# A change to a kernel

A Trainium2 kernel in raw Bass. Each change is traced through the code before it is run; then its result is given, and at the end why.

## The inputs

From the reference program:

~~~python
kernel_name = 'mk_vit_tower_d1_tok_img768_r4_1faef9'
~~~

The reference program's inputs, by name, type and shape:

~~~text
x: float32 [64, 12, 224, 224]
L0_tok_channel_weights: float32 [12, 192]
L0_attn_Wq: float32 [192, 192]
L0_attn_bq: float32 [192]
L0_attn_Wk: float32 [192, 192]
L0_attn_bk: float32 [192]
L0_attn_Wv: float32 [192, 192]
L0_attn_bv: float32 [192]
L0_ffn_w_router: float32 [4, 192]
L0_ffn_gamma1: float32 [192]
L0_ffn_beta1: float32 [192]
L0_ffn_w1: float32 [1344, 192]
L0_ffn_b1: float32 [1344]
L0_ffn_w2: float32 [384, 960]
L0_ffn_b2: float32 [384]
~~~

## The kernel

This version passes the check below. Parts that the changes do not touch are left out, as marked.

~~~python
from contextlib import ExitStack
import numpy as np
import concourse.bass as bass
from concourse import mybir
ALU = mybir.AluOpType
ACT = mybir.ActivationFunctionType
AX = mybir.AxisListType
F32 = mybir.dt.float32
F16 = mybir.dt.float16
C, SIDE, PATCH = 12, 224, 16
GRID = SIDE // PATCH
T = GRID * GRID
HT = T // 2
D = 192
DC = D // 2
E = 4
CAP = T // 2
H, DH = 12, 16
HID = 4 * D
F1 = HID + 3 * D
NF = HID // 128
Z = 2 * C + 1
ZS = Z + 1
U = E * ZS
GRP = 8
QUAD = 4
PAIR = 2
TILES = 3
PLANES = PAIR * C // TILES
PP = PLANES * GRID
XROW = PATCH * SIDE
NX = 3
NSTACK = 3
KS = 96
MISC = 4
ONE = 1
# ... lines 37 to 45 stand in the diff
for _name, _w in (("ident", 128), ("plane", TILES * PAIR * C), ("mask8", 128), ("one13", 128),
                  ("mask4", 4 * 32 + 4 * 5), ("col8", GRP), ("col4", QUAD), ("rep25", 128), ("rep13", 128),
                  ("rep12", 24), ("mask2", 24), ("emask", 2 * E), ("last", U), ("rowsel", GRID), ("half", 16)):
    CONST[_name] = (_at, _w)
    _at += _w
NCONST = _at
def constants():
    c = np.zeros((128, NCONST), np.float32)
    def put(name, a):
        a = np.asarray(a, np.float32)
        at, w = CONST[name]
        c[: a.shape[0], at:at + w] = a.reshape(a.shape[0], w)
    p, q = np.arange(128)[:, None], np.arange(128)[None, :]
    put("ident", p == q)
    plane = np.zeros((PP, TILES, PAIR * C))
    for t in range(TILES):
        for r in range(PP):
            plane[r, t, t * PLANES + r // GRID] = 1
    put("plane", plane)
    put("mask8", p // 16 == q // 16)
    put("one13", (p == q) & (p % 16 == 13))
    j = np.arange(148)[None, :]
    put("mask4", np.where(j < 128, p // 32 == j // 32, p // 32 == (j - 128) // 5))
    put("col8", p // 16 == np.arange(GRP)[None, :])
    put("col4", p // 32 == np.arange(QUAD)[None, :])
    put("rep25", (q % 32 == p)[:Z])
    put("rep13", (q % 16 == p)[:13])
    k = np.arange(24)
    put("rep12", (k[None, :] % 12 == np.arange(12)[:, None]))
    put("mask2", k[None, :] // 12 == k[:, None] // 12)
    d = np.arange(DC)[:, None, None] + DC * np.arange(2)[None, :, None]
    put("emask", d < (D >> (E - 1 - np.arange(E)))[None, None, :])
    put("last", (np.arange(U) % ZS == Z)[None, :])
    put("rowsel", p[:PP] % GRID == np.arange(GRID)[None, :])
    put("half", np.full((128, 16), -0.5))
    return c
PIECES = GRID // 2
ROUNDS = -(-CAP // 8)
AHEAD = 3
SETUP_TILES = 3
FC2 = 6
MIX_LAG = 5
def pooling(dg, m, at, more=True, turn=1.2, behind=3.5):
    ops = []
    for t in range(TILES):
        for p in range(PIECES):
            slot = at[PIECES * t + p]
            ops.append((slot, ("pool", dg, m, t, p)))
        ops.append((slot + 1, ("own_row", dg, m, t)))
        if more or TILES * m + t + NX < TILES * GRP // PAIR:
            ops.append((slot + 2, ("fetch", dg, m, t)))
    ops += [(slot + behind, ("planes", dg, m)), (slot + behind + turn, ("tok", dg, m))]
    return ops
def steadily(start, pace):
    return [start + pace * k for k in range(TILES * PIECES)]
def cost(table, ops):
    return sum(table.get(op[0], 0) for op in ops if op[0] != "fc2" or table is TENSOR or op[3] == FC2 - 1)
def evenly(plan, count, first, end, quiet=(0, 0)):
    room = [0 if quiet[0] <= k < quiet[1] else max(cost(TENSOR, plan[k]) - cost(VECTOR, plan[k]), 0.05)
            for k in range(first, end)]
    upto = np.concatenate([[0], np.cumsum(room)])
    want = (np.arange(count) + 0.5) / count * upto[-1]
    where = np.searchsorted(upto, want, side="right") - 1
    return [first + int(k) for k in where]
def rounds(plan, dg, at):
    credit, r = 0, 0
    while r < ROUNDS:
        credit = min(credit + cost(TENSOR, plan[at]) - cost(VECTOR, plan[at]), 2)
        if credit > 0:
            plan[at].append(("choose", dg, r))
            credit -= VECTOR["choose"]
            r += 1
        at += 1
    return at
def routing(dg, at):
    ops = [(at, ("take", dg)), (at + 1, ("norm1_scale", dg)), (at + 3.5, ("norm1", dg)),
           (at + 4.5, ("norm1_turn", dg)), (at + 5.5, ("norm1_key", dg)), (at + 6.5, ("own_image", dg, 0, 0))]
    at += 7.5
    for i in range(GRP):
        if i + 1 < GRP:
            ops.append((at + 1.2 * i, ("own_image", dg, i + 1, 0)))
        ops.append((at + 1.2 * i, ("first_max", dg, i)))
    at += 1.2 * GRP
    ops += [(at, ("shift1", dg)), (at + 1, ("shift1_turn", dg)), (at + 2, ("shift1_key", dg)),
            (at + 3, ("own_image", dg, 0, 1))]
    at += 4
    for i in range(GRP):
        slot = at + i + i // QUAD
        if i + 1 < GRP:
            ops.append((slot, ("own_image", dg, i + 1, 1)))
        ops.append((slot, ("first_exp", dg, i)))
    for q in range(GRP // QUAD):
        for k, name in enumerate(("first_mix", "stream", "stream_turn", "stream_norm")):
            ops.append((at + (QUAD + 1) * (q + 1) - 0.5 + (k + 0.3 if k else 0), (name, dg, q)))
    at += 14
    ops += [(at, ("gate_scale", dg)), (at + 2, ("gate_logits", dg)), (at + 5, ("gates", dg)),
            (at + 7, ("gate_rows", dg)), (at + 7.5, ("weigh", dg))]
    at += 8
    return ops, at
def choosing(dg, at):
    return [(at, ("chosen", dg)), (at + 0.5, ("spread", dg))]
def turning(dg, at):
    ops = [(at, ("turn_u", dg, 0)), (at + 0.5, ("turn_u", dg, 1)), (at + 1, ("project", dg, 0)), (at + 1.7, ("stack", dg, 0))]
    return ops + [(at + 1 + 0.5 * i, ("turn_u", dg, i)) for i in range(2, GRP)]
def in_slots(ops):
    return [(int(np.floor(slot)), op) for slot, op in sorted(ops, key=lambda o: o[0])]
def in_order(ops):
    return [op for _, op in sorted(ops, key=lambda o: o[0])]
def prologue():
    front = []
    pieces = TILES * PIECES
    for m in range(GRP // PAIR):
        for slot, op in pooling(0, m, steadily(pieces * m, 1), True, 1.2 if m == GRP // PAIR - 1 else 7, 2.2):
            if op[0] not in ("pool", "fetch") or (op[0] == "pool" and TILES * m + op[3] >= SETUP_TILES) \
                    or (op[0] == "fetch" and TILES * m + op[3] >= SETUP_TILES):
                front.append((slot, op))
    end = pieces * GRP // PAIR + 3
    first, at = routing(0, end)
    front += first + [(at + 0.5 * r, ("choose", 0, r)) for r in range(ROUNDS)]
    front += [(end + 34.5, ("fuse", 0, 0)), (at - 4.5, ("fuse", 0, 1)), (at + 0.2, ("fuse", 0, 2))]
    front += choosing(0, at + 0.5 * ROUNDS + 1)
    front += pooling(1, 0, steadily(end + 9, 0.95))
# ... lines 168 to 173 stand in the diff
    return sum(plan, [])
def opening(dg, tail):
    plan = []
    last = GRP - 1
    for i in range(GRP):
        ops = []
        plan.append(ops)
        if i == 5:
            ops.append(("gate8", dg))
        if i == 0:
            ops += [("project", dg, 1), ("stack", dg, 1)]
        if i == 3:
            ops.append(("project", dg, 2))
        ops.append(("hidden", dg, i))
        if tail:
            if i == 0:
                ops.append(("mix", dg - 1, last, H // QUAD - 1))
            if i == 1:
                ops += [("norm_turn", dg - 1, last, half) for half in range(2)]
            if i == 2:
                ops.append(("norm_back", dg - 1, last))
            if 2 <= i < 2 + FC2 // 2:
                ops += [("fc2", dg - 1, last, k) for k in range(2 * (i - 2), 2 * (i - 2) + 2)]
        if i == 1:
            ops.append(("values", dg, 0))
        if 1 <= i < 7:
            ops += [("peak", dg, 0, h) for h in range(2 * (i - 1), 2 * (i - 1) + 2)]
        if i == 5:
            ops.append(("shift", dg, 0, 0))
    ops.append(("shift", dg, 0, 1))
    return plan
RESIDUAL = {(0, 5): 0, (0, 8): 1, (1, 5): 2, (1, 8): 3, (2, 5): 4, (2, 8): 5, (3, 11): 6, (4, 2): 7}
TAKE = 25
VECTOR = {"peak": 0.52, "choose": 1.05, "first_max": 0.52, "take": 0.9, "norm1_scale": 0.9, "norm1": 0.8, "shift1": 1,
          "stream": 0.9, "stream_norm": 1.2, "gate_scale": 0.2, "gate_logits": 1.8, "gates": 2, "gate_rows": 0.4,
          "weigh": 0.6, "chosen": 0.3, "spread": 2.2, "project": 1.3, "norm_turn": 0.65, "fc2": 0.75, "gate8": 1.2, "tok": 0.25}
TENSOR = {"peak": 0.35, "score": 0.35, "mix": 0.65, "fc2": 0.89, "hidden": 2, "project": 1.33, "values": 0.66,
          "residual": 0.66, "norm_turn": 0.4, "norm_back": 0.34, "shift": 0.2, "turn_u": 0.18, "planes": 1, "tok": 0.15,
          "first_max": 0.66, "first_exp": 0.66, "first_mix": 0.7, "stream": 0.25, "stream_turn": 0.2,
          "stream_norm": 0.5, "norm1_turn": 0.2, "norm1_key": 0.35, "shift1_turn": 0.2, "shift1_key": 0.35}
def body(pool_next, with_next):
    plan = []
    for i in range(GRP):
        fill = [[] for h in range(H)]
        if i:
            fill[2] = [("shift", 0, i, 1)] + fill[2]
            for half in range(2):
                fill[2 + half] = [("norm_turn", 0, i - 1, half)] + fill[2 + half]
            fill[5] = [("norm_back", 0, i - 1)] + fill[5]
            for k in range(FC2):
                fill[4 + k] = [("fc2", 0, i - 1, k)] + fill[4 + k]
        for h in range(H):
            if (i, h) in RESIDUAL:
                fill[h] = fill[h] + [("residual", 0, RESIDUAL[i, h])]
        if i + 1 < GRP:
            fill[8] = [("shift", 0, i + 1, 0)] + fill[8]
            fill[11] = [("values", 0, i + 1)] + fill[11]
        if i + 2 < GRP:
            fill[3 if i else 0].append(("stack", 0, i + 2))
        if i + 3 < GRP:
            fill[10] = [("project", 0, i + 3)] + fill[10]
        for h in range(H):
            ops = []
            plan.append(ops)
            if i + 1 < GRP:
                ops.append(("peak", 0, i + 1, h))
            ops.append(("score", 0, i, h))
            ops += fill[h]
            if h in (MIX_LAG, QUAD + MIX_LAG):
                ops.append(("mix", 0, i, h // QUAD - 1))
            if i and h == MIX_LAG - 4:
                ops.append(("mix", 0, i - 1, H // QUAD - 1))
    if not with_next:
        plan.append([("mix", 0, GRP - 1, H // QUAD - 1)])
        plan.append([("norm_turn", 0, GRP - 1, half) for half in range(2)])
        plan.append([("norm_back", 0, GRP - 1)])
        plan.append([("fc2", 0, GRP - 1, k) for k in range(FC2)])
        return sum(plan, [])
    plan += opening(1, True)
    front, at = routing(1, TAKE)
    for slot, op in in_slots(front):
        plan[slot].append(op)
    quiet = (int(at), H * GRP)
    at = rounds(plan, 1, int(at))
    for slot, op in in_slots(choosing(1, at + 1) + turning(1, at + 4)):
        plan[slot].append(op)
    pieces = TILES * PIECES
    at = evenly(plan, pieces * (GRP // PAIR - AHEAD), 0, TAKE - 4)
    front = []
    for m in range(AHEAD, GRP // PAIR):
        front += pooling(1, m, at[pieces * (m - AHEAD):], pool_next)
    if pool_next:
        at = evenly(plan, pieces * AHEAD, TAKE + 1, len(plan) - 3, quiet)
        for m in range(AHEAD):
            front += pooling(2, m, at[pieces * m:])
    for slot, op in in_slots(front):
# ... lines 270 to 289 left out
ONE_BANK = {"planes", "tok", "norm1_turn", "norm1_key", "first_max", "shift1_turn", "shift1_key", "first_exp",
            "first_mix", "stream", "stream_turn", "stream_norm", "gate_rows", "chosen", "turn_u", "residual", "values",
            "shift", "norm_turn", "norm_back"}
def plan_ring(ops):
    place, count, closed_at, open_ = {}, [0] * MISC, [-MISC + s for s in range(MISC)], set()
    for n, op in enumerate(ops):
        opens, closes = ring_of(op)
        for key in opens:
            free = [s for s in range(MISC) if s not in open_]
# ... lines 299 to 312 left out
def link_count(op):
    if op[0] == "choose" and op[2] == ROUNDS - 1:
        return 4
    return LINKS.get(op[0], 0)
def bass_vit_tower(nc, x, cw, Wq, bq, Wk, bk, Wv, bv, w_router, gamma, beta, w1, b1, w2, b2, consts, out):
# ... lines 318 to 324 left out
    with ctx:
        def sb(name, shape, dt=F32):
            return ctx.enter_context(nc.sbuf_tensor(name, shape, dt))
        def sem(name):
            return ctx.enter_context(nc.semaphore(name))
# ... lines 330 to 333 left out
        ident = const("ident")
# ... lines 335 to 373 left out
        both = sb("both", [HT, NRES * 2 * D + 2 * GRP * U])
# ... lines 375 to 385 left out
        M = sb("M", [U, F1])
        w2T = sb("w2T", [128, NF + 2, D])
        banks = [ctx.enter_context(nc.psum_tensor(f"bank{b}", [128, 512], F32)) for b in range(8)]
        score_ps = banks[0:2]
        peak_ps = banks[2:4]
        misc_ps = banks[4:8]
# ... lines 392 to 431 left out
        late_full, late_free = sem("late_full"), sem("late_free")
# ... lines 433 to 437 left out
        su_dve, su_pe, su_act, g_zero = sem("su_dve"), sem("su_pe"), sem("su_act"), sem("g_zero")
        bias_in = sem("bias_in")
        misc_full = [sem(f"misc_full{s}") for s in range(MISC)]
        misc_free = [sem(f"misc_free{s}") for s in range(MISC)]
# ... lines 442 to 478 left out
        class At:
            def __init__(self, section, g):
# ... lines 481 to 484 left out
                self.base = [sum(rings[s][1][k] for s in before) for k in range(MISC)]
# ... lines 486 to 493 left out
        def run(eng, steps):
            def walk(section, g):
                at = At(section, g)
                for op in sections[section]:
                    if op[0] in steps:
                        steps[op[0]](at, g + op[1], *op[1:])
                    at.links += link_count(op)
            walk("pro", 0)
            for g in range(NG - 2):
                walk("loop", g)
            walk("pen", NG - 2)
            walk("last", NG - 1)
# ... lines 506 to 522 left out
        for c in range(2):
            for f0 in range(0, 11, 4):
                fs = range(f0, min(f0 + 4, 11))
                end = min(128 * (fs[-1] + 1), F1)
                late_turns.append(([(w1_in[0:min(128, F1 - 128 * f), f, DC * c:DC * c + DC], 128 * (f - f0),
                                min(128, F1 - 128 * f), DC) for f in fs], w1T[:, c, 128 * f0:end]))
# ... lines 529 to 536 left out
        def _(sp):
# ... lines 538 to 540 left out
            for m, w in enumerate((Wq, Wk, Wv)):
                sp.dma_start(wa_in[:, m, :, :], w.rearrange("(o p) d -> p o d", p=DC)).then_inc(w_in, 16)
            sp.dma_start(cw_in[:, :], cw).then_inc(w_in, 16)
            for m, b in enumerate((bq, bk)):
# ... lines 545 to 551 left out
            for m, b in enumerate((gamma, beta)):
# ... lines 553 to 564 left out
            sp.wait_ge(late_free, len(late_turns))
# ... lines 566 to 573 left out
            def stack(at, G_, dg, i):
# ... lines 575 to 577 left out
                if i >= NSTACK:
                    for half in range(2):
                        sp.wait_ge(score_full[half], 6 * (n_ - NSTACK) + 6)
                for blk, (qp, kp) in enumerate(((0, 0), (0, 1), (1, 0))):
                    for m, st, part in ((0, qs, qp), (1, ks, kp)):
                        sp.dma_start(st[DH * blk:DH * blk + DH, s, :, :].rearrange("d (c h) t -> d c (h t)", c=2),
                                     qk_dram[i % 2, m, part].rearrange("c d w -> d c w")) \
                            .then_inc(stack_in[s], 16)
            def shift(at, G_, dg, i, part):
                n_ = G_ * GRP + i
                sp.wait_ge(shift_ready, 2 * n_ + part + 1)
                sp.dma_start(qs[KS:KS + 1, i % NSTACK, 6 * part:6 * part + 6, :],
                             shiftT[:, part, :]).then_inc(shift_in[part], 16)
            def fc2(at, G_, dg, i, k):
                if k == FC2 - 1:
                    n_ = G_ * GRP + i
                    sp.wait_ge(fin_ready, n_ + 1 + ONE)
                    sp.dma_start(out[bass.ds(n_, 1)].rearrange("a (h p) d -> p (a h) d", p=HT),
                                 fin[:, i % 2, :, :]).then_inc(out_done[i % 2], 16)
            run(sp, {"project": project, "stack": stack, "shift": shift, "fc2": fc2})
            for s in range(2):
                sp.wait_ge(out_done[s], 16 * B // 2 + ONE)
        @block.tensor
        def _(pe):
            pe.wait_ge(cst_in, 16)
            pe.wait_ge(w_in, 16 * W_LOADS)
            for n_, (parts, dst) in enumerate(turns):
                if n_ == 4:
                    pe.wait_ge(su_dve, 1)
                if n_ == NT - 1:
                    pe.wait_ge(turn_free, 5)
                    for m in range(2):
                        for c in range(2):
                            for d in range(2):
                                mm = pe.matmul(banks[0][0:DC, 12 * (2 * m + c):12 * (2 * m + c) + 12],
                                               wa_T[:, m, d, DC * c:DC * c + DC], cwcT[:, d, C:2 * C],
                                               start=(d == 0), stop=(d == 1))
                    mm.then_inc(su_pe, 1)
                    for d in range(2):
                        mm = pe.matmul(banks[1][0:Z, 0:D], cwcT[:, d, :], wa_T[:, 2, d, :],
                                       start=(d == 0), stop=(d == 1))
                    mm.then_inc(su_pe, 1)
                    pe.wait_ge(su_dve, 3)
                if n_ >= MISC:
                    pe.wait_ge(turn_free, n_ - MISC + 1)
                for src, at_, r, w in parts:
                    mm = pe.transpose(misc_ps[n_ % MISC][0:w, at_:at_ + r], src, ident[0:r, 0:r])
                mm.then_inc(turn_full, 1)
            pe.wait_ge(turn_free, NT)
            pe.wait_ge(su_act, 1)
            for c in range(2):
                mm = pe.matmul(banks[2][0:13, 0:13], QKp[:, 0, c, :], QKp[:, 1, c, :],
                               start=(c == 0), stop=(c == 1))
            mm.then_inc(su_pe, 1)
            for c in range(2):
                mm = pe.matmul(banks[3][0:Z, 0:Z], GcT[:, c, :], GcT[:, c, :], start=(c == 0), stop=(c == 1))
            mm.then_inc(su_pe, 1)
            for c in range(2):
                mm = pe.matmul(banks[0][0:Z, 64:64 + E], GcT[:, c, :], RT[:, c, :],
                               start=(c == 0), stop=(c == 1))
            mm.then_inc(su_pe, 1)
            pe.wait_ge(su_dve, 4)
            pe.matmul(banks[1][:, 0:128], const("rep13", 13), A_rep[:, :, :].rearrange("p a b -> p (a b)"),
                      start=True, stop=True).then_inc(su_pe, 1)
            pe.matmul(banks[2][:, 128:276], const("rep25", Z), S_rep[:, :], start=True, stop=True) \
                .then_inc(su_pe, 1)
            pe.matmul(banks[3][:, 128:128 + D], const("rep25", Z), Gc, start=True, stop=True) \
                .then_inc(su_pe, 1)
            pe.matmul(banks[0][0:24, 128:152], const("rep12", C), S12[:, :], start=True, stop=True) \
                .then_inc(su_pe, 1)
            pe.wait_ge(su_dve, 6)
            pe.wait_ge(zeroed, 1)
            def ring(at, *key):
                slot, k = at.uses(key)
                pe.wait_ge(misc_free[slot], k)
                return misc_ps[slot], misc_full[slot]
            def fuse(at, G_, dg, part):
                if part < 2:
                    if part == 0:
                        pe.wait_ge(w12_in, 16 * W12_LOADS)
# ... lines 658 to 667 stand in the diff
                for n4, (f, end) in enumerate(M_PARTS):
                    o = banks[n4][0:U, 0:end - f]
                    for c in range(2):
                        pe.matmul(o, L[:, c, :, :].rearrange("p e z -> p (e z)"), w1T[:, c, f:end],
# ... lines 672 to 677 stand in the diff
                for t in range(TILES):
                    mm = pe.matmul(ps[0:PAIR * C, 0:T],
                                   const("plane", PP)[:, PAIR * C * t:PAIR * C * t + PAIR * C],
                                   spread_p[:, t, :, :].rearrange("p a b -> p (a b)"),
                                   start=(t == 0), stop=(t == TILES - 1))
                mm.then_inc(full, 1)
            def tok(at, G_, dg, m):
                ps, full = ring(at, "tok", (dg, m))
                pe.wait_ge(planes_out, 4 * G_ + m + 1)
                for h in range(2):
                    mm = pe.matmul(ps[0:HT, 48 * h:48 * h + 48], planesT[:, HT * h:HT * h + HT], WI[:, :],
                                   start=True, stop=True)
                mm.then_inc(full, 1)
            def turn_x(at, key, ready, n_):
                ps, full = ring(at, *key)
                pe.wait_ge(ready, n_)
                for h in range(2):
                    mm = pe.transpose(ps[:, HT * h:HT * h + HT], x_tok[:, h, :, :], ident[0:HT, 0:HT])
                mm.then_inc(full, 1)
            def norm1_turn(at, G_, dg):
                turn_x(at, ("norm1_turn", (dg,)), a_ready, G_ + 1)
            def norm1_key(at, G_, dg):
                ps, full = ring(at, "norm1_key", (dg,))
                pe.wait_ge(aT_ready, 2 * G_ + 1)
                pe.matmul(ps[:, 0:T], Abd[:, 0, :], aT[:, :], start=True, stop=True).then_inc(full, 1)
            def first_max(at, G_, dg, i):
                ps, full = ring(at, "first_max", (dg, i))
                pe.wait_ge(tm_ready, 2 * GRP * G_ + i + 1)
                for h in range(2):
                    mm = pe.matmul(ps[0:HT, T * h:T * h + T], tm[:, i % 2, HT * h:HT * h + HT], aT[:, :],
                                   start=True, stop=True)
                mm.then_inc(full, 1)
            def shift1_turn(at, G_, dg):
                turn_x(at, ("shift1_turn", (dg,)), x_ready, G_ + 1)
            def shift1_key(at, G_, dg):
                ps, full = ring(at, "shift1_key", (dg,))
                pe.wait_ge(aT_ready, 2 * G_ + 2)
                pe.matmul(ps[:, 0:T], Abd[:, 1, :], xT[:, :], start=True, stop=True).then_inc(full, 1)
            def first_exp(at, G_, dg, i):
                ps, full = ring(at, "first_exp", (dg, i))
                pe.wait_ge(tm_ready, 2 * GRP * G_ + GRP + i + 1)
                for h in range(2):
                    mm = pe.matmul(ps[0:HT, T * h:T * h + T], aT[:, HT * h:HT * h + HT], tm[:, i % 2, :],
                                   start=True, stop=True)
                mm.then_inc(full, 1)
            def first_mix(at, G_, dg, q):
                ps, full = ring(at, "first_mix", (dg, q))
                pe.wait_ge(P1_ready, GRP * G_ + QUAD * q + QUAD)
                for h in range(2):
                    for j in range(QUAD):
                        mm = pe.matmul(ps[32 * j:32 * j + 32, 0:T], a_tok[:, h, QUAD * q + j, :], P1[:, j, h, :],
                                       start=(h == 0), stop=(h == 1))
                        if h == 1:
                            mm.then_inc(mixed1, 1)
            def stream(at, G_, dg, q):
                ps, full = ring(at, "stream", (dg, q))
                pe.wait_ge(uT_ready, 2 * G_ + q + 1)
                for h in range(2):
                    mm = pe.transpose(ps[0:HT, 128 * h:128 * h + 128], uT[:, HT * h:HT * h + HT], ident)
                mm.then_inc(full, 1)
            def stream_turn(at, G_, dg, q):
                ps, full = ring(at, "stream_turn", (dg, q))
                pe.wait_ge(z_ready, 2 * G_ + q + 1)
                for h in range(2):
                    mm = pe.transpose(ps[:, HT * h:HT * h + HT], z_tok[:, h, QUAD * q:QUAD * q + QUAD, :],
                                      ident[0:HT, 0:HT])
                mm.then_inc(full, 1)
            def stream_norm(at, G_, dg, q):
                ps, full = ring(at, "stream_norm", (dg, q))
                pe.wait_ge(zT_ready, 2 * G_ + q + 1)
                for h in range(2):
                    mm = pe.matmul(ps[0:HT, 148 * h:148 * h + 148], zT[:, q, HT * h:HT * h + HT], WR[:, :],
                                   start=True, stop=True)
                mm.then_inc(full, 1)
            def gate_rows(at, G_, dg):
                ps, full = ring(at, "gate_rows", (dg,))
                pe.wait_ge(prob_ready, G_ + 1)
                for h in range(2):
                    mm = pe.transpose(ps[0:GRP * E, HT * h:HT * h + HT], prob[:, h, :], ident[0:HT, 0:HT])
                mm.then_inc(full, 1)
            def chosen(at, G_, dg):
# ... lines 759 to 761 left out
                for h in range(2):
                    mm = pe.transpose(ps[0:HT, 32 * h:32 * h + 32], rows[:, HT * h:HT * h + HT],
                                      ident[0:32, 0:32])
                mm.then_inc(full, 1)
            def turn_u(at, G_, dg, i):
                ps, full = ring(at, "turn_u", (dg, i))
                pe.wait_ge(u_ready, G_ + 1)
                for h in range(2):
                    mm = pe.transpose(ps[0:U, HT * h:HT * h + HT],
                                      u_tok[:, GRP * h + i, :, :], ident[0:HT, 0:HT])
# ... lines 772 to 778 left out
            def hidden(at, G_, dg, i):
                if at.section == "pro":
                    pe.wait_ge(su_act, 2)
# ... lines 782 to 790 left out
            def project(at, G_, dg, i):
                if at.section == "pro":
                    pe.wait_ge(su_act, 2)
                pe.wait_ge(UT_ready, GRP * G_ + i + 1)
                for n_, m in enumerate("qk"):
                    ps, full = ring(at, m, (dg, i))
                    for c in range(2):
                        f = HID + D * n_ + DC * c
                        mm = pe.matmul(ps[0:DC, T * c:T * c + T], M[:, f:f + DC], UT[:, i, :],
                                       start=True, stop=True)
                    mm.then_inc(full, 1)
            def values(at, G_, dg, i):
                ps, full = ring(at, "values", (dg, i))
                for h in range(2):
                    mm = pe.matmul(ps[0:HT, D * h:D * h + D], UT[:, i, HT * h:HT * h + HT],
                                   M[:, HID + 2 * D:F1], start=True, stop=True)
                mm.then_inc(full, 1)
            def peak(at, G_, dg, i, h):
                s = h % 2
                if h == 0:
                    pe.wait_ge(stack_in[i % NSTACK], 96 * (len(range(i % NSTACK, GRP, NSTACK)) * G_ + i // NSTACK + 1))
                pe.wait_ge(peak_free[s], 6 * (GRP * G_ + i) + h // 2 + ONE)
                for q in range(2):
                    mm = pe.matmul(peak_ps[s][0:HT, T * q:T * q + T],
                                   qs[0:KS, i % NSTACK, h, HT * q:HT * q + HT], ks[0:KS, i % NSTACK, h, :],
                                   start=True, stop=True)
                mm.then_inc(peak_full[s], 1)
            def shift(at, G_, dg, i, part):
                ps, full = ring(at, "shift", (dg, i, part))
                pe.wait_ge(peaks_ready, 2 * (GRP * G_ + i) + part + 1)
                for q in range(2):
                    mm = pe.transpose(ps[0:6, HT * q:HT * q + HT], peaks[:, part, q, :], ident[0:HT, 0:HT])
                mm.then_inc(full, 1)
            def score(at, G_, dg, i, h):
                s = h % 2
                if h % 6 == 0:
                    pe.wait_ge(shift_in[h // 6], 16 * (GRP * G_ + i + 1) + ONE)
                pe.wait_ge(score_free[s], 6 * (GRP * G_ + i) + h // 2 + ONE)
                for k in range(2):
                    mm = pe.matmul(score_ps[s][0:HT, T * k:T * k + T],
                                   ks[:, i % NSTACK, h, HT * k:HT * k + HT], qs[:, i % NSTACK, h, :],
                                   start=True, stop=True)
                mm.then_inc(score_full[s], 1)
            def mix(at, G_, dg, i, c):
                ps, _ = ring(at, "O", (dg, i, c))
                if c == 0:
                    pe.wait_ge(vals_ready, GRP * G_ + i + 1)
                for s in range(2):
                    pe.wait_ge(score_free[s], 6 * (GRP * G_ + i) + 2 * c + 2 + ONE)
                for q in range(2):
                    for j in range(QUAD):
                        h = QUAD * c + j
                        mm = pe.matmul(ps[32 * j:32 * j + 32, 0:T], vals[:, i % 2, q, h, :], Pb[:, (H * i + h) % NP, q, :],
                                       start=(q == 0), stop=(q == 1))
                        if q == 1:
                            mm.then_inc(mixed, 1)
            def norm_turn(at, G_, dg, i, half):
                ps, full = ring(at, "norm_turn", (dg, i, half))
                pe.wait_ge(oT_ready, 3 * (GRP * G_ + i + 1))
                for c in range(3):
                    mm = pe.transpose(ps[0:HT, 128 * c:128 * c + 128], oT[:, c, HT * half:HT * half + HT], ident)
                mm.then_inc(full, 1)
            def norm_back(at, G_, dg, i):
                ps, full = ring(at, "norm_back", (dg, i))
                pe.wait_ge(on_ready, 2 * (GRP * G_ + i + 1) + ONE)
                for c in range(2):
                    for half in range(2):
                        mm = pe.transpose(ps[0:DC, T * c + HT * half:T * c + HT * half + HT],
                                          on_tok[:, half, DC * c:DC * c + DC], ident[0:HT, 0:HT])
                mm.then_inc(full, 1)
            def fc2(at, G_, dg, i, k):
                slot, n_ = at.uses(("B", (dg, i)))
                if k == 0:
                    pe.wait_ge(misc_free[slot], n_)
                h, parts = k // 3, range(NF + 2)[3 * (k % 3):3 * (k % 3) + 3]
                if k == 2:
                    pe.wait_ge(onT_ready, GRP * G_ + i + 1)
                for f in parts:
                    w = 128 if f < NF else DC + f - NF
                    lhs = hid[:, i, f, HT * h:HT * h + HT] if f < NF else onT[0:w, f - NF, HT * h:HT * h + HT]
                    mm = pe.matmul(misc_ps[slot][0:HT, D * h:D * h + D], lhs, w2T[0:w, f, :],
# ... lines 872 to 878 stand in the diff
                     "chosen": chosen, "turn_u": turn_u, "residual": residual, "hidden": hidden,
                     "project": project, "values": values, "peak": peak, "shift": shift, "score": score,
                     "mix": mix, "norm_turn": norm_turn, "norm_back": norm_back, "fc2": fc2})
        @block.scalar
        def _(act):
            act.dma_start(xt[:, 0, :], x_tile(0, 0)).then_inc(x_in[0], 16)
            act.wait_ge(w_in, 16 * W_LOADS)
            for t in range(1, NX):
                act.dma_start(xt[:, t, :], x_tile(0, t)).then_inc(x_in[t], 16)
            act.wait_ge(pooled, 1)
            act.dma_start(xt[:, 0, :], x_tile(0, NX)).then_inc(x_in[0], 16)
            for n_, (parts, dst) in enumerate(turns):
                if n_ == NT - 1:
                    act.wait_ge(su_pe, 1)
                    act.copy(QKp[:, :, :, 0:12], banks[0][0:DC, 0:48].rearrange("p (m c k) -> p m c k", m=2, c=2)) \
                        .then_inc(su_act, 1)
                act.wait_ge(turn_full, n_ + 1)
                rows_ = parts[0][3]
                cols = parts[-1][1] + parts[-1][2]
                src = misc_ps[n_ % MISC][0:rows_, 0:cols]
                if len(dst.shape) == 3:
                    src = src.rearrange("p (c e) -> p c e", c=2)
                act.copy(dst, src).then_inc(turn_free, 1)
            def fuse(at, G_, dg, part):
                if part < 2:
# ... lines 904 to 910 stand in the diff
                    dst, src = M[:, f:end], banks[n4][0:U, 0:end - f]
                    if f == HID:
                        dst = dst.rearrange("u (n d h) -> u n h d", d=DH, h=H // 2)
                        src = src.rearrange("u (n h d) -> u n h d", d=DH, h=H // 2)
                    last = act.copy(dst, src)
                last.then_inc(su_act, 1)
            def ring(at, *key):
                slot, k = at.uses(key)
                act.wait_ge(misc_full[slot], k + 1)
                return misc_ps[slot], misc_free[slot]
            def fetch(at, G_, dg, m, t):
                n_ = TILES * m + t
                act.wait_ge(pooled, 12 * G_ + n_ + 1)
                over, n_ = divmod(n_ + NX, TILES * GRP // PAIR)
                act.dma_start(xt[:, n_ % NX, :], x_tile(G_ + over, n_)).then_inc(x_in[n_ % NX], 16)
            def planes(at, G_, dg, m):
                ps, free = ring(at, "planes", (dg, m))
                evac(planesT[:, :], ps[0:PAIR * C, 0:T], free, planes_out, 4 * G_ + m + 1)
            def evac(dst, src, free, ready, n_):
                act.copy(dst, src).then_inc(ready, 1)
                act.wait_ge(ready, n_)
                act.sem_inc(free, 1)
            def norm1_turn(at, G_, dg):
                ps, free = ring(at, "norm1_turn", (dg,))
                evac(aT[:, :], ps[:, 0:T], free, aT_ready, 2 * G_ + 1)
            def norm1_key(at, G_, dg):
                ps, free = ring(at, "norm1_key", (dg,))
                evac(tT[:, :], ps[:, 0:T], free, tT_ready, 2 * G_ + 1)
            def shift1_turn(at, G_, dg):
                ps, free = ring(at, "shift1_turn", (dg,))
                evac(xT[:, :], ps[:, 0:T], free, aT_ready, 2 * G_ + 2)
            def shift1_key(at, G_, dg):
                ps, free = ring(at, "shift1_key", (dg,))
                act.wait_ge(tm_ready, 2 * GRP * G_ + GRP)
                evac(tT[:, :], ps[:, 0:T], free, tT_ready, 2 * G_ + 2)
            def first_exp(at, G_, dg, i):
                ps, free = ring(at, "first_exp", (dg, i))
                act.activation(P1[:, i % QUAD, :, :].rearrange("p a b -> p (a b)"), ps[0:HT, 0:2 * T], ACT.Exp,
                               scale=float(D) ** -0.5).then_inc(P1_ready, 1)
                act.wait_ge(P1_ready, GRP * G_ + i + 1)
                act.sem_inc(free, 1)
            def first_mix(at, G_, dg, q):
                slot, k = at.uses(("first_mix", (dg, q)))
                act.wait_ge(mixed1, GRP * G_ + QUAD * q + QUAD)
                act.sem_inc(misc_full[slot], 1)
                ps, free = ring(at, "first_mix", (dg, q))
                evac(uT[:, :], ps[:, 0:T], free, uT_ready, 2 * G_ + q + 1)
            def stream_turn(at, G_, dg, q):
                ps, free = ring(at, "stream_turn", (dg, q))
                evac(zT[:, q, :], ps[:, 0:T], free, zT_ready, 2 * G_ + q + 1)
            def gate_exp(at, G_, dg):
                act.wait_ge(gates_in, G_ + 1)
                act.activation(soft[:, 1, :], soft[:, 0, :], ACT.Exp).then_inc(gates_exp, 1)
            def residual(at, G_, dg, i):
                ps, free = ring(at, "residual", (dg, i))
                act.wait_ge(fin_ready, GRP * G_ + max(i - NRES + 1, 0) + ONE)
                for h in range(2):
                    last = act.activation(resid[:, i % NRES, h, :], ps[0:HT, D * h:D * h + D], ACT.Identity,
                                          bias=lg[:, h, i, 4:5], scale=var[:, 5, GRP * h + i:GRP * h + i + 1])
                last.then_inc(resid_ready, 1)
                act.wait_ge(resid_ready, GRP * G_ + i + 1)
                act.sem_inc(free, 1)
            def values(at, G_, dg, i):
                ps, free = ring(at, "values", (dg, i))
                evac(vals[:, i % 2, :, :, 0:DH], ps[0:HT, 0:2 * D].rearrange("p (a h d) -> p a h d", a=2, d=DH),
                     free, vals_ready, GRP * G_ + i + 1)
            def turn_u(at, G_, dg, i):
                ps, free = ring(at, "turn_u", (dg, i))
                evac(UT[:, i, :], ps[0:U, 0:T], free, UT_ready, GRP * G_ + i + 1)
            def hidden(at, G_, dg, i):
                for b in range(NF // 2):
                    ps, free = ring(at, "hid", (dg, i, b))
                    act.activation(hid[:, i, 2 * b:2 * b + 2, :].rearrange("p a b -> p (a b)"),
                                   ps[:, 0:2 * T], ACT.Gelu).then_inc(free, 1)
            def project(at, G_, dg, i):
                n_ = GRP * G_ + i
                act.wait_ge(qk_out, 16 * n_ + ONE)
                for m in range(2):
                    slot, k = at.uses(("qk"[m], (dg, i)))
                    act.wait_ge(misc_full[slot], k + 1)
                    act.copy(qk16[:, m, 0, :, :].rearrange("p c t -> p (c t)"), misc_ps[slot][0:DC, 0:2 * T]) \
                        .then_inc(hi_ready, 1)
            def shift(at, G_, dg, i, part):
                n_ = GRP * G_ + i
                ps, free = ring(at, "shift", (dg, i, part))
                act.wait_ge(shift_in[part], 16 * n_ + ONE)
                evac(shiftT[:, part, :], ps[0:6, 0:T], free, shift_ready, 2 * n_ + part + 1)
# ... lines 998 to 1015 left out
            run(act, {"fuse": fuse, "fetch": fetch, "planes": planes, "norm1_turn": norm1_turn,
                      "norm1_key": norm1_key, "shift1_turn": shift1_turn, "shift1_key": shift1_key,
# ... lines 1018 to 1022 left out
        def _(dve):
# ... lines 1024 to 1045 left out
            def fuse(at, G_, dg, part):
                if part == 0:
# ... lines 1048 to 1050 left out
            def tok(at, G_, dg, m):
                ps, free = ring(at, "tok", (dg, m))
                dve.tensor_copy(tok_raw[:, m, :], ps[0:HT, 0:96]).then_inc(free, 1)
            def take(at, G_, dg):
                slot, k_ = at.uses(("tok", (dg, GRP // PAIR - 1)))
# ... lines 1056 to 1155 left out
            def choose(at, G_, dg, r):
                settled(dve)
                chain(at, dve.max(top8[:, :], rows[:, :]))
                if r == ROUNDS - 1:
# ... lines 1160 to 1162 left out
                if r == ROUNDS - 1:
# ... lines 1164 to 1206 left out
            def peak(at, G_, dg, i, h):
# ... lines 1208 to 1210 left out
                dve.tensor_reduce(peaks[:, h // 6, :, h % 6],
                                  peak_ps[s][0:HT, 0:2 * T].rearrange("p (q k) -> p q k", q=2),
# ... lines 1213 to 1268 left out
            done(dve.tensor_tensor(G, G, banks[1][0:Z, 0:D], ALU.add))
# ... lines 1270 to 1275 left out
            dve.tensor_copy(A_rep[:, :, 0:13], banks[2][0:13, 0:13].unsqueeze(1).broadcast_to([13, 8, 13]))
            dve.tensor_scalar(S_rep[:, 0:128].rearrange("p (a b) -> p a b", a=4)[:, :, 0:Z],
                              banks[3][0:Z, 0:Z].unsqueeze(1).broadcast_to([Z, 4, Z]), 1.0 / D, None, ALU.mult)
            dve.tensor_scalar(S12[:, :].rearrange("p (a b) -> p a b", a=2),
                              banks[3][0:C, 0:C].unsqueeze(1).broadcast_to([C, 2, C]), 1.0 / D, None, ALU.mult)
            dve.tensor_copy(S_rep[:, 128:148].rearrange("p (a b) -> p a b", a=4)[:, :, 0:E],
                            banks[0][0:Z, 64:64 + E].unsqueeze(1).broadcast_to([Z, 4, E]))
# ... lines 1283 to 1295 left out
            done(dve.tensor_tensor(Abd[:, 0, :], banks[1][:, 0:128], const("mask8"), ALU.mult))
            dve.tensor_tensor(Abd[:, 1, :], Abd[:, 0, :], const("one13"), ALU.add)
            dve.tensor_tensor(WR[:, :], banks[2][:, 128:276], const("mask4"), ALU.mult)
            for j in range(QUAD):
                dve.tensor_scalar(G4[:, j, :], banks[3][:, 128:128 + D], const("col4")[:, j:j + 1], None,
                                  ALU.mult)
            dve.tensor_tensor(WI[:, 0:24], banks[0][0:24, 128:152], const("mask2", 24), ALU.mult)
            dve.tensor_copy(WI[:, 24:48], ident[0:24, 0:24]).then_inc(su_dve, 1)
            run(dve, {"fuse": fuse, "pool": pool, "tok": tok, "take": take, "norm1_scale": norm1_scale, "norm1": norm1,
# ... lines 1305 to 1309 left out
        def _(pool_e):
# ... lines 1311 to 1352 left out
            run(gp, {"own_row": own_row, "norm1_scale": norm1_scale, "gate_scale": gate_scale,
# ... lines 1354 to 1373 left out
~~~

## The check

Each version is built for the chip and then run in the instruction-level simulator with its race detector on. The run must end, and the outputs must be finite and agree with the reference within bounds. A version can fail by a data race, a semaphore race, a deadlock, NaN or inf, wrong values, a read of memory that it has not written, or a refusal by the build. The simulator fills memory that was never written with NaN and refuses most reads of bytes that still belong to an earlier tile.

## Change 1, to the kernel above

~~~diff
--- before.py
+++ after.py
@@ -37,9 +37,12 @@
 W_LOADS = 15
 W12_LOADS = 5
 NP = 8
+WARM = (50, 36, 70, 44)
 NRES = 5
 REPLACED = -1.0
 LATE_W1 = 6
+LATE_BANKS = 3
+SPARE = (392, 512)
 M_PARTS = ((0, HID // 2), (HID // 2, HID), (HID, HID + 2 * D), (HID + 2 * D, F1))
 CONST = {}
 _at = 0
@@ -168,6 +171,8 @@
     late = pooling(1, 1, steadily(end + 29, 0.65))
     front += [(at + 0.5 * ROUNDS + 1.7 + 0.5 * (op[0] == "tok") if op[0] in ("planes", "tok") else slot, op)
               for slot, op in late]
+    front += [(slot, ("warm", n_)) for slot, n_ in ((end + 4.4, WARM[0]), (end + 18.05, WARM[1]), (at - 1.05, WARM[2]),
+                                                    (at + 0.5 * ROUNDS + 0.9, WARM[3]))]
     plan = [in_order(front + turning(0, at + 0.5 * ROUNDS + 3))] + opening(0, False)
     for slot, op in in_slots(pooling(1, 2, steadily(1, 0.24))):
         plan[min(slot, len(plan) - 1)].append(op)
@@ -658,10 +663,10 @@
                     else:
                         pe.wait_ge(su_dve, 7)
                     for n_ in range(LATE_W1 * part, LATE_W1 if part == 0 else len(late_turns)):
-                        if n_ >= MISC:
-                            pe.wait_ge(late_free, n_ - MISC + 1)
+                        if n_ >= LATE_BANKS:
+                            pe.wait_ge(late_free, n_ - LATE_BANKS + 1)
                         for src, at_, r, w in late_turns[n_][0]:
-                            mm = pe.transpose(banks[n_ % MISC][0:w, at_:at_ + r], src, ident[0:r, 0:r])
+                            mm = pe.transpose(banks[n_ % LATE_BANKS][0:w, at_:at_ + r], src, ident[0:r, 0:r])
                         mm.then_inc(late_full, 1)
                     return
                 pe.wait_ge(late_free, len(late_turns))
@@ -672,6 +677,10 @@
                                   start=(c == 0), stop=False)
                     mm = pe.matmul(o, const("last", 1), b1_in[:, f:end], start=False, stop=True)
                 mm.then_inc(su_pe, 1)
+            def warm(at, G_, n_):
+                for k in range(n_):
+                    pe.matmul(peak_ps[1][:, SPARE[0]:SPARE[1]], ident, ident[:, 0:SPARE[1] - SPARE[0]],
+                              start=True, stop=True)
             def planes(at, G_, dg, m):
                 ps, full = ring(at, "planes", (dg, m))
                 pe.wait_ge(masked, 4 * G_ + m + 1)
@@ -872,7 +881,7 @@
                                    start=(f == 0), stop=(f == NF + 1))
                 if k == FC2 - 1:
                     mm.then_inc(misc_full[slot], 1)
-            run(pe, {"fuse": fuse, "planes": planes, "tok": tok, "norm1_turn": norm1_turn, "norm1_key": norm1_key,
+            run(pe, {"warm": warm, "fuse": fuse, "planes": planes, "tok": tok, "norm1_turn": norm1_turn, "norm1_key": norm1_key,
                      "first_max": first_max, "shift1_turn": shift1_turn, "shift1_key": shift1_key,
                      "first_exp": first_exp, "first_mix": first_mix, "stream": stream,
                      "stream_turn": stream_turn, "stream_norm": stream_norm, "gate_rows": gate_rows,
@@ -904,7 +913,7 @@
                     for n_ in range(LATE_W1 * part, LATE_W1 if part == 0 else len(late_turns)):
                         parts, dst = late_turns[n_]
                         act.wait_ge(late_full, n_ + 1)
-                        act.copy(dst, banks[n_ % MISC][0:parts[0][3], 0:parts[-1][1] + parts[-1][2]]).then_inc(late_free, 1)
+                        act.copy(dst, banks[n_ % LATE_BANKS][0:parts[0][3], 0:parts[-1][1] + parts[-1][2]]).then_inc(late_free, 1)
                     return
                 act.wait_ge(su_pe, 10)
                 for n4, (f, end) in enumerate(M_PARTS):
~~~

### Trace

1. Hunks in order.
- Constants: `WARM = (50, 36, 70, 44)`, `LATE_BANKS = 3`, `SPARE = (392, 512)`.
- `prologue`: four `("warm", n_)` ops are added to `front`, before `in_order`.
- PE `fuse`, parts 0 and 1: late transposes use `banks[n_ % 3]` instead of `% 4`, and the `late_free` wait follows.
- PE `warm`: n_ matmuls into `peak_ps[1][:, 392:512]`, with no wait and no increment.
- PE `run` table: `warm` is added.
- ACT `fuse`: the late copy reads `banks[n_ % 3]`.

2. Which bank does `warm` write? `peak_ps = banks[2:4]`, so `peak_ps[1]` is `banks[3]`. Columns 392..511 are 120 fp32 on all 128 partitions, inside one 2 KiB bank. The operands are `ident` as a 128x128 stationary and `ident[:, 0:120]` as the moving side, both in SBUF and loaded before `pe.wait_ge(cst_in, 16)` passes. The shapes agree and the operands are legal.

3. Call signature: `steps[op[0]](at, g + op[1], *op[1:])` with op `("warm", 50)` gives `warm(at, 50, 50)`. It matches `warm(at, G_, n_)`, and `G_` is unused. `LINKS.get` returns 0. `ring_of` is left out, so its answer for an unknown name cannot be read. `warm` is in no other engine's printed table.

4. Late turns with three banks. Turns 0, 1 and 2 go to banks 0, 1 and 2. Turn 3 goes to bank 0 and waits `late_free >= 1`; turn 6, the first of part 1, waits `>= 4` on bank 0, which turn 3 used. ACT copies in order with one increment each, from the same `n_ % LATE_BANKS`. Turn n therefore starts only after copy n-3 has read its bank. The last turn follows the same formula. This closes, and bank 3 is no longer touched by late turns, some of which are 512 columns wide (four parts at 128 each).

5. Slot positions. In `routing(0, end)`, `at` goes end+7.5, +9.6 = end+17.1, +4 = 21.1, +14 = 35.1, +8 = end+43.1. `ROUNDS` is ceil(98/8) = 13. This gives:
- warm 50 at end+4.4
- warm 36 at end+18.05
- fuse 0 at end+34.5
- fuse 1 at end+38.6
- warm 70 at end+42.05
- gate_rows at end+42.1
- fuse 2 at end+43.3
- warm 44 at at+7.4 = end+50.5
- chosen at end+50.6

6. Warm 50: can it meet DVE's setup reads of `banks[3]` (S_rep, S12 and G4)? Before its op stream PE has `pe.wait_ge(su_dve, 6)`. G4's reads stand before the WI copy that increments `su_dve`, but some increments are in left-out lines, so the exact number is not shown. There is a second path: `planes` and `tok` of group 0 precede this warm on PE and depend on DVE `pool` ops, which are issued after the whole DVE setup on a strict FIFO. No printed line points to an overlap.

7. Warm 36: between it and warm 50 no printed op uses `banks[3]`. `first_max`, `shift1` and the rest use the misc ring, banks 4..7. It is clean.

8. Warm 70 comes after fuse 1. ACT may still be copying late turns, but only from banks 0..2 (step 4). The next writer of bank 3 is fuse 2 on the same engine, and matmuls run in program order. Its first matmul per part has `start=(c == 0)`, so bits left in the bank are harmless. It is clean.

9. Warm 44 comes after fuse 2. Fuse 2 on PE loops over `M_PARTS` and writes `banks[n4][0:U, 0:end - f]`. For n4 = 3, f = 1152 and end = 1344, so it writes `banks[3][0:104, 0:192]`. It then does `mm.then_inc(su_pe, 1)`. ACT waits `act.wait_ge(su_pe, 10)` and copies banks 0, 1, 2 and then 3 into M, with `last.then_inc(su_act, 1)` after the last one.

10. What does PE do between fuse 2 and warm 44? The slots from end+43.3 to end+50.5 hold only `choose` rounds (DVE) among the printed PE candidates. `planes`/`tok` of `pooling(1, 0)` are at end+31.5 and end+32.7. Those of `pooling(1, 1)` are moved to at+8.2 and later. `chosen` is at at+7.5, and `turning` starts at at+9.5. PE therefore goes straight from the last M matmul to 44 matmuls into bank 3.

11. Does any wait hold warm 44 until ACT has read bank 3? The consumers wait with `pe.wait_ge(su_act, 2)`, but that stands in `project` and `hidden`, at at+10.5 and later. `warm` itself has no wait. The waits before it, `late_free` and those of gate_rows, concern events earlier than ACT's M copies. Nothing orders the two.

12. Are the accesses really in conflict? The bytes differ: ACT reads columns 0..191 and PE writes 392..511. The Trainium skill's PSUM page says, however, that a TensorE write and a ScalarE read of one bank and quadrant at the same time raise `PSUM_COLLISION`, even at disjoint columns, so the guard must be by bank. The partitions 0..103 of the read lie in quadrants that the 128-partition write covers.

13. Can they overlap in time? Both sides become free at the same `su_pe` increment: PE runs 44 matmuls of 120 columns, while ACT runs three larger copies and then the bank 3 copy. If ACT is late, the overlap may shift, but no line prevents it. The first of the 44 could already meet a prompt ACT, and the bank 3 copy falls inside the burst on a natural schedule.

14. Values: later peaks write columns 0..391 with `start=True`, and DVE reads `0:2 * T` = 0..391 only. Spare columns are never read, and no accumulation group is open during a warm, so the numbers would stay right. PE's first `peak` on bank 3 comes after `project`, hence after `su_act` 2. No added wait can deadlock.

15. Weighing. The late-bank change and the first three warms hold. The fault is warm 44: a TensorE write into bank 3, unordered against ACT's copy of `banks[3][0:104, 0:192]` into M. The forecast is a PSUM bank conflict reported as a race. The remaining doubt is whether the detector judges this pair by bank or only by bytes, which are disjoint.

Verdict before the run: it fails with a data race (chance of passing: 35 in 100).

### Result

The version failed with a data race.

~~~text
PsumBankConflict: PSUM bank conflict (core 0): Activation READ(bank3) and the earlier PE WRITE(bank3) both use PSUM bank 3, partitions 0-31, and nothing orders them: the earlier instruction is PE instruction #346 and engine Activation is only synchronized with PE instructions through #337.
Prior Instruction I-1647 :  PE Matmult out=[dt.float32@bank3_set+392:[[512, 128], [1, 120]]] in=[dt.float32@cst_set:[[1062, 128], [1, 120]], dt.float32@cst_set:[[1062, 128], [1, 128]]] start_tensor_calc=True stop_tensor_calc=True tile_size=(128, 128) tile_position=(0, 0) 
Current Instruction I-14424 : ACT TensorCopy out=[dt.float32@M_set+1152:[[1344, 104], [1, 192]]] in=[dt.float32@bank3_set:[[512, 104], [1, 192]]]  update:S[su_act]++1
~~~

## Trying a fix

Steps 9 to 12 found it. PE #346 is a matmul of the `WARM[3]` burst at columns 392..511; the ACT copy into `M` at 1152 reads bank 3 and knows PE only through #337. That burst alone needs `su_act` at 2 first.

~~~diff
--- before.py
+++ after.py
@@ -679,4 +679,6 @@
                 mm.then_inc(su_pe, 1)
             def warm(at, G_, n_):
+                if n_ == WARM[3]:
+                    pe.wait_ge(su_act, 2)
                 for k in range(n_):
                     pe.matmul(peak_ps[1][:, SPARE[0]:SPARE[1]], ident, ident[:, 0:SPARE[1] - SPARE[0]],
~~~

The second `su_act` increment sits on ACT's last copy into `M`, the bank 3 read, so the burst now follows it. The four counts in `WARM` differ, so only the last burst waits. ACT's part 2 of `fuse` needs `su_pe` at 10, which PE reaches before the burst, so no cycle is visible. The remaining risk is an earlier burst against DVE's setup reads, whose `su_dve` counts are partly left out. Chance of passing: 92 in 100.

The patched version passed the check.

The patched version passed, so the run confirms that the burst was short of an order after ACT's last M copy; it was not run on a chip. The patch cures the fault and keeps all four bursts at full length. It gives up the last burst's overlap with ACT's copies of banks 0 to 3. The PE ops between the burst and `project`, such as `chosen` and the first two `turn_u`, now stand behind that wait too; `project` already waited for the same `su_act` count.

## Why change 1 failed

The rule goes by bank and 32-partition quadrant, not by bytes, as the message and the Trainium skill's PSUM page both have it. In the original kernel the same copy was safe: the next bank 3 writer, `peak`, came after `project`, which waits `su_act` at 2.

On a chip an overlap raises `PSUM_COLLISION`, and a colliding read can return wrong data, here wrong weights in M. Whether the two overlap there was not run.

The trace in hindsight. Steps 9 to 12 decided it and hold. The result settles the doubt of step 15: the detector judges by bank although the columns are disjoint.

Steps 3 and 6 rested partly on left-out lines (`ring_of`, the `su_dve` increments). The patched version keeps all four bursts, and neither point tripped the check. The second path of step 6 can rest only on `m` from 1 to 3: the filter on `SETUP_TILES` takes the `pool` ops of `m` = 0 out of the op stream that follows the setup. Step 13's timing was a guess; the message reports only the missing order. Step 14 finds the numbers right because no one reads the spare columns, which leaves out what a collision can do to ACT's read of the others. The trace named no second fault, and the patched version showed none.

To carry over. When matmuls are put into unused columns of a PSUM bank, list every other engine's access to that bank, in the 32-partition quadrants that they write, on either side of them. Find the wait or chain of waits that orders each one, since disjoint columns give no protection.
